# A change to a kernel

A Trainium2 kernel in raw Bass. Each change is traced through the code before it is run; then its result is given, and at the end why.

## The inputs

From the reference program:

~~~python
kernel_name = 'mk_xattn_ffn_d2_seqx_r8_1c0767'
~~~

The reference program's inputs, by name, type and shape:

~~~text
x: float32 [4, 256, 256]
ctx_512: float32 [4, 256, 64]
mask_SxS2_bk1: bool [256, 256]
mask_BxS2_bf0: bool [4, 256]
L0_xattn_W_k: float32 [64, 64]
L0_xattn_b_k: float32 [64]
L0_xattn_ln_gamma: float32 [256]
L0_xattn_ln_beta: float32 [256]
L0_ffn_gate_w: float32 [256, 8]
L0_ffn_w1: float32 [8, 256, 1024]
L0_ffn_b1: float32 [8, 1024]
L0_ffn_w2: float32 [8, 1024, 256]
L0_ffn_b2: float32 [8, 256]
L0_ffn_wd: float32 [8, 256, 32]
L0_ffn_wu: float32 [8, 32, 256]
L0_ffn_sw1: float32 [256, 1024]
L0_ffn_sb1: float32 [1024]
L0_ffn_sw2: float32 [1024, 256]
L0_ffn_sb2: float32 [256]
L0_ffn_swd: float32 [256, 32]
L0_ffn_swu: float32 [32, 256]
L1_xattn_Wq: float32 [64, 64]
L1_xattn_bq: float32 [64]
L1_xattn_Wk: float32 [64, 64]
L1_xattn_bk: float32 [64]
L1_ffn_lut: float32 [16]
L1_ffn_gate_idx: int32 [688, 256]
L1_ffn_up_idx: int32 [688, 256]
L1_ffn_down_idx: int32 [256, 688]
~~~

## The kernel

This version passes the check below. Parts that the changes do not touch are left out, as marked.

~~~python
from contextlib import ExitStack
import concourse.bass as bass
from concourse import mybir
F32 = mybir.dt.float32
F32R = mybir.dt.float32r
BF16 = mybir.dt.bfloat16
I32 = mybir.dt.int32
U32 = mybir.dt.uint32
U8 = mybir.dt.uint8
ALU = mybir.AluOpType
ACT = mybir.ActivationFunctionType
AX = mybir.AxisListType
P = 128
B, S, D = 4, 256, 256
NTOK = B * S
T = NTOK // P
HT = T // 2
DK = D // P
H = 64
E, TOPK, RANK = 8, 2, 32
HID = 1024
CAP = int(NTOK * 1.25 / E)
SLOTS = TOPK * CAP
NF = HID // P
STEPS = NF + 1
UNITS = E + 2
UTOK = NTOK // 2
AHEAD = 6
LAG = 2
RING = 3
INTER, LUTN = 688, 16
NG = -(-INTER // P)
LASTG = INTER - (NG - 1) * P
FULL = INTER - LASTG
GATE0, UP0, BOTH0, DOWN0 = 0, DK * FULL, 2 * DK * FULL, 2 * DK * FULL + DK * P
GRING, GLAG = 4, 3
LUTW = DOWN0 + NG * D
JOBS = E
JW = LUTW // JOBS
JOPS = 21
SHARE = 3
BIG = 1.0e6
LOWEST = -3.4028235e38
CONSTS = 9 + E
TOKEN = D + TOPK
ROW = TOKEN + 1
def program(nc, t):
    xbuf = t["xbuf"]
    ctx = ExitStack()
    with ctx:
        def sb(name, shape, dt=F32):
            return ctx.enter_context(nc.sbuf_tensor(name, shape, dt))
        def sem(name):
            return ctx.enter_context(nc.semaphore(name))
        ident = sb("ident", [P, P])
        before = sb("before", [P, P], BF16)
# ... lines 57 to 130 left out
        hb = [ctx.enter_context(nc.psum_tensor(f"hb{i}", [P, 512], F32)) for i in range(RING)]
        yb = [ctx.enter_context(nc.psum_tensor(f"yb{i}", [P, 512], F32)) for i in range(2)]
        tb = [ctx.enter_context(nc.psum_tensor(f"tb{i}", [P, 512], F32)) for i in range(2)]
        rb = ctx.enter_context(nc.psum_tensor("rb", [P, 512], F32))
# ... lines 135 to 163 left out
        bst_ok = sem("bst_ok")
# ... lines 165 to 204 left out
        mm2 = sem("mm2")
        third_mm = sem("third_mm")
        y_read = sem("y_read")
        shared_read = sem("shared_read")
        lk = sem("lk")
        nmr_ok = sem("nmr_ok")
# ... lines 211 to 222 left out
        def third(pack, src, q):
            return pack[src, :, q * 3 * D:(q + 1) * 3 * D].rearrange("p (s n) -> p s n", n=D)
        def blocks_of(shared):
            return UTOK // P if shared else SLOTS // P
        def hidden(s, shared, turn):
            if shared:
                at = turn * NF * SLOTS + s % RING * UTOK
                return h32[:, at:at + UTOK]
            at = (turn * NF + s) * SLOTS
            return h32[:, at:at + SLOTS]
        def product(r):
            return h32[:, r * 2 * S:r * 2 * S + S]
        def gate_of(r):
            return h32[:, r * 2 * S + S:(r + 1) * 2 * S]
        def u_is(u, n):
            return isinstance(u, int) and u == n
        def exp_rows(which, b):
            if b < 2:
                return sm[:, b, :, :]
            if which == 0:
                return scores[:, 2 * b:2 * b + 2, :]
            return xg[:, b - 2, 0:2, 0:S]
        def columns_of(shared):
            return UTOK if shared else SLOTS
        @block.sync
        def _(sp):
# ... lines 249 to 272 left out
            def refill(u, src, turn):
                for q in range(3):
                    sp.wait_ge(w_lo_ok, (u - 1) * STEPS + 3 * q + 3)
                    sp.dma_start(raw1[:, 3 * q:3 * q + 3, :], third(t["w1pack"], src, q)).then_inc(raw1_in[q], 16)
                if u_is(u, 2):
                    sp.wait_ge(mm2, STEPS)
                elif not u_is(u, 1):
                    sp.wait_ge(third_mm, u - 2)
                for q in range(3):
                    sp.dma_start(raw2[:, turn, 3 * q:3 * q + 3, :], third(t["w2pack"], src, q))\
                        .then_inc(raw2_in[turn][q], 16)
            def load_rows(u, turn, reused=True):
                rows = t["xbuf"][u - 1, :, :]
                sp.wait_ge(scattered, 16 * T * TOPK)
                if u_is(u, 1):
                    sp.wait_ge(sc_mm, B)
                if reused:
                    sp.wait_ge(wsel_ok, u - 2)
                sp.dma_start(xg[:, turn, 0:2, :], rows[0:2 * P, :].rearrange("(c p) d -> p c d", p=P))\
                    .then_inc(xg_in[turn], 16)
                sp.dma_start(xg[0:H, turn, 2, :], rows[2 * P:SLOTS, :]).then_inc(xg_in[turn], 16)
                sp.dma_start(xg[H:P, turn, 2, D:ROW], rows[2 * P:SLOTS, D:ROW]).then_inc(xg_in[turn], 16)
            def keep_x(half):
                ts = slice(HT * half, HT * half + HT)
                rows = t["xacc"][UTOK * half:UTOK * half + UTOK, :]
                sp.dma_start(rows.rearrange("(i p) d -> p i d", p=P), x[:, ts, :]).then_inc(x_kept, 16)
# ... lines 299 to 303 left out
            refill(2, 2, 0)
            sp.wait_ge(shared_read, 2)
            keep_x(0)
            def load_codes(job):
                sp.wait_ge(lk, job * JOPS - JOPS + 4)
                at = slice(job * JW, job * JW + JW) if isinstance(job, int) else bass.ds(job * JW, JW)
                sp.dma_start(idx32[:, :], t["idx"][:, at]).then_inc(idx_in, 16)
# ... lines 311 to 330 left out
        def _(gp):
# ... lines 332 to 365 left out
            done = {"vare": 0}
            def inv_std(stage, b, eps):
                ts = slice(2 * b, 2 * b + 2)
                gp.wait_ge(mv_ok[stage], 2 * b + 2)
                gp.tensor_scalar(vare[:, stage, ts], mv[:, stage, ts, 1], eps, None, ALU.add).then_inc(vare_ok, 1)
                done["vare"] += 1
                gp.wait_ge(vare_ok, done["vare"])
                gp.tensor_tensor(rstd[:, stage, ts], vare[:, stage, ts], minus_half[:, :], ALU.pow)\
                    .then_inc(rstd_ok[stage], 1)
            def split_lo(j, slot):
                gp.wait_ge(w_hi_ok, j + 1)
                gp.tensor_tensor(w_lo[:, slot, :], raw1[:, slot, :], w_hi[:, slot, :].bitcast(F32), ALU.subtract)\
                    .then_inc(w_lo_ok, 1)
            def gain(b):
                gp.wait_ge(sm_in, 2 * b + 2)
                both = exp_rows(0, b)
                gp.tensor_tensor(both, both, gamma[:, :].unsqueeze(1).broadcast_to([P, 2, S]), ALU.mult)\
                    .then_inc(gain_ok, 1)
            for b in range(B):
                inv_std(0, b, 1e-5)
            gp.wait_ge(ln_in, 32)
            for b in range(B):
                inv_std(1, b, S * 1e-6)
                split_lo(b, b)
                gain(b)
            inv_std(2, 0, 1e-5)
            inv_std(2, 1, 1e-5)
            for j in range(4, STEPS - 3):
                split_lo(j, j)
            inv_std(2, 2, 1e-5)
            inv_std(2, 3, 1e-5)
            for j in range(6, STEPS):
                split_lo(j, j)
            gp.wait_ge(xbuf_zero, 16 * E + 16)
            rows = t["xbuf"].rearrange("e s d -> (e s) d")
            def scatter(tile):
                for k in range(TOPK):
                    gp.indirect_dma_start(rows, bass.IndirectOffsetOnAxis(ap=put_i[:, tile, k:k + 1], axis=0),
                                          xn[:, tile, :], None, bounds_check=E * SLOTS - 1, oob_is_err=False)\
                        .then_inc(scattered, 16)
            for half in range(2):
                gp.wait_ge(put_ok, half + 1)
                gp.wait_ge(wtok_ok, half + 1)
                for tile in range(HT * half, HT * half + HT):
                    scatter(tile)
            gp.wait_ge(w_lo_ok, STEPS + SHARE)
            for j in range(STEPS + SHARE, STEPS + AHEAD):
                split_lo(j, j % STEPS)
            acc_third = t["xacc"].rearrange("r (h d) -> (r h) d", d=P)
            def scatter_y(u, turn):
                gp.wait_ge(slot_ok, u)
                if not u_is(u, 1):
                    gp.wait_ge(y_out[0], u * 32 - 32)
                    gp.wait_ge(y_out[1], u * 16 - 16)
                gp.wait_ge(y_read, u * 3)
                gp.wait_ge(x_kept, 32)
                for c in range(2):
                    gp.indirect_dma_start(t["xacc"], bass.IndirectOffsetOnAxis(ap=slot_i[:, turn, c:c + 1], axis=0),
                                          ysb[:, c, :], None, compute_op=ALU.add).then_inc(y_out[0], 16)
                gp.indirect_dma_start(acc_third, bass.IndirectOffsetOnAxis(ap=slot_i[:, turn, 2:3], axis=0),
                                      ysb[:, 2, 0:P], None, compute_op=ALU.add).then_inc(y_out[1], 16)
            def unit(u, turn):
                for s in range(STEPS):
                    split_lo(u * STEPS + s + AHEAD, (s + AHEAD) % STEPS)
                    if s == 2 and not u_is(u, 1):
                        scatter_y(u - 1, 1 - turn)
            for u in range(1, E + 1):
                unit(u, u % 2)
            for s in range(STEPS - AHEAD):
                split_lo((E + 1) * STEPS + s + AHEAD, s + AHEAD)
            scatter_y(E, 0)
            inv_std(3, 0, 1e-5)
            inv_std(3, 1, 1e-5)
            inv_std(4, 0, 1e-5)
            for n in range(B * NG):
                gp.wait_ge(prod_ok, n + 1)
                r = n % GRING
                gp.tensor_tensor(h_lo[:, r, 0:S], product(r), h_hi[:, r, 0:S].bitcast(F32), ALU.subtract)\
                    .then_inc(g_lo_ok, 1)
                if n == 1:
                    inv_std(4, 1, 1e-5)
                elif n == 3:
                    inv_std(3, 2, 1e-5)
                elif n == 4:
                    inv_std(3, 3, 1e-5)
                elif n == 8:
                    inv_std(4, 2, 1e-5)
                elif n == 13:
                    inv_std(4, 3, 1e-5)
        @block.tensor
        def _(pe):
            pe.wait_ge(ctx_in, 32)
            for n in range(2):
                pe.matmul(hb[n][0:H, :], projw[:, 0, :], ctxT[:, n * 512:(n + 1) * 512], start=True, stop=True)\
                    .then_inc(proj_mm, 1)
            pe.wait_ge(consts_ok, CONSTS)
            def transpose_p(b):
                pe.wait_ge(p_ok, 2 * b + 2)
                if b >= 2:
                    pe.wait_ge(pT_sb, b - 1)
                for i in range(2):
                    for k in range(2):
                        mm = pe.transpose(tb[b % 2][:, k * S + i * P:k * S + (i + 1) * P],
                                          xn[:, 2 * b + i, k * P:(k + 1) * P], ident[:, :])
                mm.then_inc(pT_mm, 1)
            def mix(b):
                pe.wait_ge(pT_sb, b + 1)
                pe.wait_ge(proj_sb, 3 + b)
                if b >= 2:
                    pe.wait_ge(outT_sb, b - 1)
                for k in range(2):
                    mm = pe.matmul(yb[b % 2][0:H, 0:S], kv[:, 2 * b + k, :], pT[:, b % 2, k, :],
                                   start=(k == 0), stop=(k == 1))
                mm.then_inc(outT_mm, 1)
            def similar(b):
                pe.wait_ge(outT_sb, b + 1)
                if b == RING:
                    pe.wait_ge(sm_in, 2)
                for i in range(2):
                    mm = pe.matmul(hb[b % RING][:, i * S:(i + 1) * S], outT[:, b % 2, i * P:(i + 1) * P],
                                   kvT[:, b * S:(b + 1) * S], start=True, stop=True)
                mm.then_inc(sim_mm, 1)
            def values(b):
                for j in (2 * b, 2 * b + 1):
                    mm = pe.matmul(hb[2][:, j * H:(j + 1) * H] if b == 0 else rb[:, j * H:(j + 1) * H],
                                   ctxT[:, j * P:(j + 1) * P], projw[:, 0, :], start=True, stop=True)
                mm.then_inc(proj_mm, 1)
            transpose_p(0)
            values(0)
            transpose_p(1)
            mix(0)
            values(1)
            similar(0)
            mix(1)
            transpose_p(2)
            values(2)
            similar(1)
            mix(2)
            transpose_p(3)
            values(3)
# ... lines 506 to 514 left out
            def score(b):
                pe.wait_ge(qk_sb, 4)
                if b == 3:
                    pe.wait_ge(sc_sb, 3)
                for i in range(2):
                    mm = pe.matmul(sc_banks[b][:, i * S:(i + 1) * S], qT[:, b // 2, b % 2, i * P:(i + 1) * P],
                                   kT[:, b * S:(b + 1) * S], start=True, stop=True)
                mm.then_inc(sc_mm, 1)
            score(0)
            score(1)
            def transpose_rows(rows, blocks, width):
                for k in range(DK):
                    for c in range(blocks):
                        n = min(P, width - c * P)
                        mm = pe.transpose(tb[k][:, c * P:c * P + n], rows(c)[0:n, k * P:(k + 1) * P],
                                          ident[0:n, 0:n])
                mm.then_inc(xT_mm, 1)
            def token_rows(half):
                pe.wait_ge(xn_ok, HT * half + HT)
                if half:
                    pe.wait_ge(xT_lo_ok, 1)
                transpose_rows(lambda c: xn[:, HT * half + c, :], HT, UTOK)
            def logits_of(half):
                pe.wait_ge(xT_lo_ok, half + 1)
                for n in range(2 * DK):
                    k, a = n % DK, (xT_hi, xT_lo)[n // DK]
                    mm = pe.matmul(lt_banks[half][:, :], gate_parts[:, k, :], a[:, half, k, :],
                                   start=(n == 0), stop=(n == 3))
                mm.then_inc(logitsT_mm, 1)
            def logits_rows(half):
                pe.wait_ge(logitsT_sb, half + 1)
                for j in range(HT):
                    at = (HT * half + j) * P
                    mm = pe.transpose(ct_banks[half][:, j * 2 * E:(j + 1) * 2 * E], logitsT[:, at:at + P],
                                      ident[0:2 * E, 0:2 * E])
                mm.then_inc(logits_mm, 1)
# ... lines 551 to 566 left out
            def first(g, u, s, shared, turn):
                pe.wait_ge(w_lo_ok, g + 1)
                if not isinstance(g, int) or g >= RING:
                    pe.wait_ge(h32_ok, g - RING + 1)
                n = columns_of(shared)
                terms = [(w, a, k) for k in range(DK) for w, a in ((w_hi, xT_hi), (w_lo, xT_hi), (w_hi, xT_lo))]
                for i, (w, a, k) in enumerate(terms):
                    mm = pe.matmul(hb[s % RING][:, 0:n], w[:, s, k * P:(k + 1) * P], a[:, turn, k, 0:n],
                                   start=(i == 0), stop=(i == len(terms) - 1))
                mm.then_inc(mm1, 1)
            def second(g, s, shared, turn, loads=None):
                if loads is not None and s % 3 == 0:
                    pe.wait_ge(raw2_in[turn][s // 3], loads)
                pe.wait_ge(h32_ok, g + 1)
                for c in range(blocks_of(shared)):
                    rows = slice(c * P, (c + 1) * P)
                    mm = pe.matmul(yb[c // 2][:, (c % 2) * D:(c % 2 + 1) * D],
                                   hidden(s, shared, turn)[:, rows] if s < NF else lowrank[:, rows],
                                   raw2[:, turn, s, :],
                                   start=(s == 0 and c % 2 == 0), stop=(s == STEPS - 1), skip_group_check=True)
                mm.then_inc(mm2, 1)
            def third_block(u, turn):
                if u_is(u, 1):
                    pe.wait_ge(shared_read, 2)
                else:
                    pe.wait_ge(y_read, u * 3 - 3)
                rows = slice(2 * P, SLOTS)
                for s in range(STEPS):
# ... lines 595 to 600 left out
            def unit(u, turn, shared=False, after_shared=False, rows=None):
                pe.wait_ge(xT_lo_ok, u + 2 if not shared or u else 1)
                loads = (u - turn) * 8 + 16
                for s in range(STEPS):
                    g = u * STEPS + s
                    first(g, u, s, shared, turn)
                    if s == LAG + 1:
                        if after_shared:
                            pe.wait_ge(shared_read, 2)
                        elif u_is(u, 0):
                            pe.wait_ge(sc_sb, 2)
                        elif shared:
                            pe.wait_ge(y_read, u * 3 - 3)
                        else:
                            pe.wait_ge(y_read, u * 3 - 4)
                        second(g - s, 0, shared, turn, loads)
                    if s > LAG:
                        second(g - LAG, s - LAG, shared, turn, loads)
                    elif s < LAG and (not isinstance(u, int) or u > 0):
                        second(g - LAG, STEPS + s - LAG, after_shared, 1 - turn)
                        if s == LAG - 1 and not after_shared:
                            third_block(u - 1, 1 - turn)
                    if rows is not None and s == 5:
                        rows(u + 1, 1 - turn)
                    if u_is(u, 0):
                        if s == 0:
                            logits_rows(0)
                            token_rows(1)
                            count(0)
                        elif s == 1:
                            logits_of(1)
                        elif s == 2:
                            logits_rows(1)
                        elif s == 3:
                            count(1)
                        elif s == 4:
                            score(2)
                        elif s == 5:
                            score(3)
            def expert_rows(u, turn):
                pe.wait_ge(xT_lo_ok, u + 1)
                if u_is(u, 1):
                    pe.wait_ge(sc_sb, B)
                if isinstance(u, int):
                    pe.wait_ge(xg_in[turn], 48 * ((u + 1) // 2))
                else:
                    pe.wait_ge(xg_in[turn], (u + turn) * 24)
                transpose_rows(lambda c: xg[:, turn, c, :], 3, SLOTS)
            def shared_rows(u, turn):
                pe.wait_ge(xT_lo_ok, u + 1)
                transpose_rows(lambda c: xn[:, 4 + c, :], 4, UTOK)
# ... lines 652 to 673 left out
            def gate_up(b, f):
                n = b * NG + f
                if n < GRING:
                    if n == GRING - 1:
                        pe.wait_ge(shared_read, 4)
                    pe.wait_ge(h32_ok, UNITS * STEPS)
                else:
# ... lines 681 to 692 left out
            def down(b, f):
                n = b * NG + f
                if n == NG:
                    pe.wait_ge(shared_read, 4)
                if f == 0 and b >= 2:
                    pe.wait_ge(x4_ok, b - 1)
                pe.wait_ge(g_lo_ok, n + 1)
                K = P if f < NG - 1 else LASTG
                for i in range(2):
                    for j, (h, w) in enumerate(((h_hi, gw_hi), (h_lo, gw_hi), (h_hi, gw_lo))):
                        at = DOWN0 + f * D
                        mm = pe.matmul(down_banks[b % 2][:, i * D:(i + 1) * D], h[0:K, n % GRING, i * P:(i + 1) * P],
                                       w[0:K, at:at + D], start=(f == 0 and i == 0 and j == 0),
                                       stop=(f == NG - 1 and j == 2), skip_group_check=True)
                mm.then_inc(down_mm, 1)
            pe.wait_ge(lk, JOBS * JOPS)
            transpose_x3(0)
            for n in range(B * NG + GLAG):
                if n < B * NG:
                    gate_up(n // NG, n % NG)
                if n >= GLAG:
                    down((n - GLAG) // NG, (n - GLAG) % NG)
                if n % NG == 4 and n // NG + 1 < B:
                    transpose_x3(n // NG + 1)
        @block.scalar
        def _(act):
            def copy(dst, src, scale=1.0):
                return act.activation(dst, src, ACT.Copy, scale=scale)
            def pT_copy(b):
                act.wait_ge(pT_mm, b + 1)
                if b >= 2:
                    act.wait_ge(outT_mm, b - 1)
                copy(pT[:, b % 2, :, :], tb[b % 2][:, :].rearrange("p (k s) -> p k s", k=2)).then_inc(pT_sb, 1)
            def outT_copy(b):
                act.wait_ge(outT_mm, b + 1)
                if b >= 2:
                    act.wait_ge(sim_mm, b - 1)
                copy(outT[:, b % 2, :], yb[b % 2][0:H, 0:S]).then_inc(outT_sb, 1)
            def exps(which, b):
                for i in range(2):
                    tile = 2 * b + i
                    act.wait_ge(nmx_ok, 2 * (which * B + b) + i + 1)
                    row = exp_rows(which, b)[:, i, :]
                    act.activation(row, row, ACT.Exp, bias=nmx[:, which, tile:tile + 1],
                                   scale=rstd[:, 3, tile:tile + 1] if which else 1.0, accum_out=esum[:, which, tile:tile + 1]).then_inc(exp_ok, 1)
            def split_hi(j, slot, u):
                act.wait_ge(raw1_in[slot // 3], u * 16 + 16)
                if not isinstance(j, int) or j >= STEPS:
                    act.wait_ge(mm1, j - STEPS + 1)
                copy(w_hi[:, slot, :], raw1[:, slot, :]).then_inc(w_hi_ok, 1)
            def standard_sim(b):
                act.wait_ge(nmr_ok, b + 1)
                for i in range(2):
                    tile = 2 * b + i
                    act.activation(exp_rows(0, b)[:, i, :], hb[b % RING][:, i * S:(i + 1) * S], ACT.Identity,
                                   bias=nmr[:, tile:tile + 1], scale=rstd[:, 1, tile:tile + 1]).then_inc(sm_in, 1)
# ... lines 749 to 755 left out
            def values_copy(b):
                act.wait_ge(proj_mm, 3 + b)
                bank = hb[2] if b == 0 else rb
                copy(kv[:, 2 * b:2 * b + 2, :],
                     bank[:, :].rearrange("p (t h) -> p t h", h=H)[:, 2 * b:2 * b + 2, :]).then_inc(proj_sb, 1)
# ... lines 761 to 773 left out
            standard_sim(1)
            exps(0, 0)
            outT_copy(3)
            split_hi(2, 2, 0)
            standard_sim(2)
            exps(0, 1)
            for n in range(4):
                act.wait_ge(qk_mm, n + 1)
# ... lines 782 to 786 left out
            standard_sim(3)
            exps(0, 2)
            for j in range(4, STEPS - 3):
                split_hi(j, j, 0)
            def score_copy(b):
                act.wait_ge(sc_mm, b + 1)
                copy(scores[:, 2 * b:2 * b + 2, :], sc_banks[b][:, :].rearrange("p (i s) -> p i s", i=2),
                     scale=float(H) ** -0.5).then_inc(sc_sb, 1)
            def rows_hi(count, turn, width):
                act.wait_ge(xT_mm, count)
                for k in range(DK):
                    copy(xT_hi[:, turn, k, 0:width], tb[k][:, 0:width]).then_inc(xT_hi_ok, 1)
            def logits_copy(half):
                act.wait_ge(logitsT_mm, half + 1)
                copy(logitsT[:, half * UTOK:(half + 1) * UTOK], lt_banks[half][0:2 * E, :]).then_inc(logitsT_sb, 1)
            def logits_exp(half):
                ts = slice(HT * half, HT * half + HT)
                act.wait_ge(ldiff_ok, half + 1)
                act.activation(lexp[:, ts, :], ldiff[:, ts, :], ACT.Exp).then_inc(lexp_ok, 1)
            score_copy(0)
            score_copy(1)
            exps(0, 3)
            rows_hi(1, 0, UTOK)
            logits_copy(0)
# ... lines 811 to 815 left out
            def gelu(u, g, s, shared, turn):
                n = columns_of(shared)
                act.wait_ge(mm1, g + 1)
                if shared:
                    if g >= RING:
                        act.wait_ge(mm2, g - RING + 1)
                elif s == 0 and not u_is(u, 1):
                    if u_is(u, 2):
                        act.wait_ge(mm2, STEPS)
                    else:
                        act.wait_ge(third_mm, u - 2)
                elif s == NF:
                    if u_is(u, 1):
                        act.wait_ge(mm2, STEPS)
                    else:
                        act.wait_ge(third_mm, u - 1)
                bank = hb[s % RING]
                if s < NF:
                    expert = 0 if shared else u
                    act.activation(hidden(s, shared, turn), bank[:, 0:n], ACT.Gelu, bias=b1[:, expert, s:s + 1])\
                        .then_inc(h32_ok, 1)
                else:
                    act.activation(lowrank[0:RANK, 0:n], bank[0:RANK, 0:n], ACT.Gelu).then_inc(h32_ok, 1)
            def read_y(u, g, turn):
                act.wait_ge(mm2, g)
                if not isinstance(u, int) or u > 1:
                    act.wait_ge(y_out[0], u * 32 - 32)
                act.wait_ge(wsel_ok, u)
                for c in range(2):
                    copy(ysb[:, c, :], yb[0][:, c * D:(c + 1) * D], scale=wsel[:, turn, c:c + 1]).then_inc(y_read, 1)
                act.wait_ge(third_mm, u)
                if not isinstance(u, int) or u > 1:
                    act.wait_ge(y_out[1], u * 16 - 16)
                copy(ysb[:, 2, 0:P], yb[1][:, 0:P], scale=wsel[:, turn, 2:3]).then_inc(y_read, 1)
            def unit(u, turn, shared=False, after_shared=False, width=0):
                for s in range(STEPS):
                    g = u * STEPS + s
                    gelu(u, g, s, shared, turn)
                    if u_is(u, 0):
                        if s == 1:
                            logits_copy(1)
                        elif s == 2:
                            logits_exp(1)
                        elif s in (5, 6):
                            score_copy(s - 3)
                    if s == 1 and not after_shared and (not isinstance(u, int) or u > 0):
                        read_y(u - 1, u * STEPS, 1 - turn)
                    next_unit = s + AHEAD >= STEPS
                    if not u_is(u, 0 if not next_unit else E + 1):
                        split_hi(g + AHEAD, (s + AHEAD) % STEPS, u + (s + AHEAD) // STEPS)
                    if s == 6 and width:
                        rows_hi(u + 3, 1 - turn, width)
                    if u_is(u, E + 1) and s == 7:
                        exps(1, 0)
            unit(0, 0, shared=True)
            rows_hi(3, 1, SLOTS)
            unit(1, 1, after_shared=True, width=SLOTS)
            with act.Fori(2, E - 1, 2) as u:
                unit(u, 0, width=SLOTS)
                unit(u + 1, 1, width=SLOTS)
            unit(E, 0, width=UTOK)
            unit(E + 1, 1, shared=True)
            def x3T_copy(b):
                act.wait_ge(x3T_mm, b + 1)
                if b >= 2:
                    act.wait_ge(gu_mm, (b - 1) * NG)
                copy(xT_hi[:, b % 2, :, 0:S], tb[b % 2][:, :].rearrange("p (k s) -> p k s", k=DK)).then_inc(x3T_hi, 1)
            x3T_copy(0)
            exps(1, 1)
            for n in range(B * NG):
                b, f = n // NG, n % NG
                if n == 9:
                    exps(1, 2)
                    exps(1, 3)
                act.wait_ge(gu_mm, n + 1)
                bank = ffn_banks[n % GRING]
                if f < NG - 1:
                    act.activation(gate_of(n % GRING), bank[:, 0:S], ACT.Silu).then_inc(silu_ok, 1)
                else:
                    act.activation(gate_of(n % GRING)[0:LASTG, :], bank[H:H + LASTG, 0:S], ACT.Silu).then_inc(silu_ok, 1)
                if f == 4 and b + 1 < B:
                    x3T_copy(b + 1)
        @block.vector
        def _(dve):
            n_bst = {"n": 0}
            n_sm = {"n": 0}
            def stats(stage, tile, src):
                dve.bn_stats(bst[:, tile, :], src).then_inc(bst_ok, 1)
                n_bst["n"] += 1
                dve.wait_ge(bst_ok, n_bst["n"])
                dve.bn_aggr(mv[:, stage, tile, :], bst[:, tile, :]).then_inc(mv_ok[stage], 1)
            def normalise(stage, tile, dst, src, done):
                dve.tensor_scalar(dst, src, mv[:, stage, tile, 0:1], rstd[:, stage, tile:tile + 1],
                                  ALU.subtract, ALU.mult).then_inc(done, 1)
            def own(ins):
                ins.then_inc(sm_step, 1)
                n_sm["n"] += 1
                dve.wait_ge(sm_step, n_sm["n"])
            lut_i = lut[:, :].bitcast(I32)
            low_byte = idx32[:, :].bitcast(U8).rearrange("p (n b) -> p n b", b=4)[:, :, 0]
            def lookup(job, slot):
                A, Q, C, U = (pick[:, i, :] for i in range(4))
                m1, m2, m3 = (bits[:, i, :] for i in range(3))
                at = slice(job * JW, job * JW + JW)
                def mask(m, n):
                    dve.tensor_scalar(m, low_byte, 1 << n, None, ALU.bitwise_and).then_inc(lk, 1)
                def pair(dst, n):
                    dve.tensor_scalar(dst, bit0[:, :], lut_x[:, n:n + 1], lut_i[:, 2 * n:2 * n + 1], ALU.bitwise_and,
                                      ALU.bitwise_xor).then_inc(lk, 1)
                def keep_or(dst, m, src):
                    dve.copy_predicated(dst, m, src).then_inc(lk, 1)
                def done(n):
                    dve.wait_ge(lk, job * JOPS + n)
                if slot == 0:
                    dve.wait_ge(idx_in, 16 * job + 16)
                    dve.tensor_scalar(bit0[:, :], idx32[:, :], 31, 31, ALU.logical_shift_left, ALU.arith_shift_right)\
                        .then_inc(lk, 1)
                    mask(m1, 1)
                elif slot == 1:
                    mask(m2, 2)
                    mask(m3, 3)
                    done(1)
                elif slot == 2:
                    pair(A, 0)
# ... lines 940 to 983 left out
            def first_stats(b):
                dve.wait_ge(x_in[b], 16)
                for tile in (2 * b, 2 * b + 1):
                    stats(0, tile, x[:, tile, :])
            def first_norm(b):
                dve.wait_ge(rstd_ok[0], b + 1)
                for tile in (2 * b, 2 * b + 1):
                    normalise(0, tile, xn[:, tile, 0:D], x[:, tile, :], p_ok)
# ... lines 992 to 1003 left out
            def sim_stats(b):
                dve.wait_ge(sim_mm, b + 1)
                for i in range(2):
                    stats(1, 2 * b + i, hb[b % RING][:, i * S:(i + 1) * S])
            def offsets(b):
                ts = slice(2 * b, 2 * b + 2)
                dve.wait_ge(rstd_ok[1], b + 1)
                dve.scalar_tensor_tensor(out=nmr[:, ts], in0=mv[:, 1, ts, 0], scalar=-1.0,
                                         in1=rstd[:, 1, ts], op0=ALU.mult, op1=ALU.mult).then_inc(nmr_ok, 1)
            def sim_rows(b):
                dve.wait_ge(gain_ok, b + 1)
                for i in range(2):
                    col = slice(2 * b + i, 2 * b + i + 1)
                    row = exp_rows(0, b)[:, i, :]
                    own(dve.tensor_tensor_reduce(row, row, beta[:, :], 1.0, LOWEST, ALU.add, ALU.max, mx[:, 0, col]))
                    dve.tensor_scalar(nmx[:, 0, col], mx[:, 0, col], -1.0, 0.0, ALU.mult, ALU.add).then_inc(nmx_ok, 1)
            def add_probs(which, b, stage, rows=(0, 1)):
                ts = slice(2 * b, 2 * b + 2)
                dve.wait_ge(exp_ok, 2 * (which * B + b) + 2)
                if rows[0] == 0:
                    own(dve.reciprocal(rsum[:, which, ts], esum[:, which, ts]))
                for i in rows:
                    tile = 2 * b + i
                    own(dve.scalar_tensor_tensor(out=x[:, tile, :], in0=exp_rows(which, b)[:, i, :],
                                                 scalar=rsum[:, which, tile:tile + 1], in1=x[:, tile, :],
                                                 op0=ALU.mult, op1=ALU.add))
                    stats(stage, tile, x[:, tile, :])
            def norm_x(stage, b, done):
                dve.wait_ge(rstd_ok[stage], b + 1)
                for tile in (2 * b, 2 * b + 1):
                    normalise(stage, tile, xn[:, tile, 0:D], x[:, tile, :], done)
            def rows_lo(count, turn, width):
                for k in range(DK):
                    dve.wait_ge(xT_hi_ok, (count - 1) * DK + k + 1)
                    ins = dve.tensor_tensor(xT_lo[:, turn, k, 0:width], tb[k][:, 0:width],
                                            xT_hi[:, turn, k, 0:width].bitcast(F32), ALU.subtract)
                ins.then_inc(xT_lo_ok, 1)
# ... lines 1041 to 1049 left out
            sim_rows(1)
            add_probs(0, 0, 2)
            sim_stats(3)
            offsets(3)
            sim_rows(2)
            add_probs(0, 1, 2)
            norm_x(2, 0, xn_ok)
            sim_rows(3)
            norm_x(2, 1, xn_ok)
            add_probs(0, 2, 2)
            rows_lo(1, 0, UTOK)
            add_probs(0, 3, 2)
            norm_x(2, 2, xn_ok)
            norm_x(2, 3, xn_ok)
            n_rt = {"n": 0}
            def rts(ins):
                ins.then_inc(rt, 1)
                n_rt["n"] += 1
            def rt_wait():
                dve.wait_ge(rt, n_rt["n"])
# ... lines 1070 to 1093 left out
                for k in range(TOPK):
                    rts(dve.tensor_scalar(base[:, ts, k:k + 1], topf[:, ts, k:k + 1], float(SLOTS), float(k * CAP),
                                          ALU.mult, ALU.add))
            def route(half):
                ts = slice(HT * half, HT * half + HT)
                dve.wait_ge(lexp_ok, half + 1)
                rts(dve.tensor_reduce(lrs[:, ts], lexp[:, ts, 0:E], AX.X, ALU.add))
                dve.wait_ge(counts_mm, half + 1)
                dve.wait_ge(onehot_ok, half + 1)
                rts(dve.tensor_tensor(poh[:, ts, :, :], onehot[:, ts, :, :],
                                      counts[half].rearrange("p (t k e) -> p t k e", t=HT, k=TOPK), ALU.mult))
                rt_wait()
                rts(dve.reciprocal(lrs[:, ts], lrs[:, ts]))
                rts(dve.tensor_reduce(pos[:, ts, :], poh[:, ts, :, :], AX.X, ALU.add))
                rt_wait()
                dve.tensor_tensor(xn[:, ts, D:TOKEN], lexp[:, ts, E:E + TOPK],
                                  lrs[:, ts].unsqueeze(2).broadcast_to([P, HT, TOPK]), ALU.mult).then_inc(wtok_ok, 1)
                rts(dve.tensor_scalar(over[:, ts, :], pos[:, ts, :], float(CAP), BIG, ALU.is_ge, ALU.mult))
                rts(dve.tensor_tensor(put_f[:, ts, :], pos[:, ts, :], base[:, ts, :], ALU.add))
                rt_wait()
                rts(dve.tensor_tensor(put_f[:, ts, :], put_f[:, ts, :], over[:, ts, :], ALU.add))
                rt_wait()
                dve.tensor_copy(put_i[:, ts, :], put_f[:, ts, :]).then_inc(put_ok, 1)
            choose(0)
            route(0)
            rows_lo(2, 1, UTOK)
            def build_mask(b):
                tiles = slice(2 * b, 2 * b + 2)
                dve.wait_ge(mask_in, 32)
                own(dve.tensor_tensor(mask_add[:, tiles, :], mask_u8[:, :, :],
                                      pad_u8[:, b, :].unsqueeze(1).broadcast_to([P, 2, S]), ALU.max))
                own(dve.tensor_reduce(dead[:, tiles], mask_add[:, tiles, :], AX.X, ALU.min))
                own(dve.tensor_scalar(mask_add[:, tiles, :], mask_add[:, tiles, :], -1.0e36, None, ALU.mult))
            def dead_rows():
                own(dve.tensor_scalar(dead[:, :], dead[:, :], 3.0e38, 1.0e10, ALU.mult, ALU.mult))
                own(dve.tensor_tensor(dead[:, :], dead[:, :], dead[:, :], ALU.subtract))
            def weights_of(u, turn):
                if not isinstance(u, int) or u > 1:
                    dve.wait_ge(y_read, u * 3 - 6)
                    dve.wait_ge(wsel_ok, u - 1)
                dve.wait_ge(xg_in[turn], u * 24 + 24 if turn else u * 24)
                dve.tensor_tensor(wrow[:, :, :], xg[:, turn, :, D:TOKEN], round_of[:, :, :], ALU.mult).then_inc(wr_ok, 1)
                if not u_is(u, 1) and not u_is(u, 2):
                    dve.wait_ge(y_out[0], u * 32 - 64)
                    dve.wait_ge(y_out[1], u * 16 - 32)
                dve.tensor_scalar(slot_i[:, turn, 0:2], xg[:, turn, 0:2, TOKEN], 1.0, None, ALU.subtract)
                dve.tensor_scalar(slot_i[:, turn, 2:3], xg[:, turn, 2, TOKEN:ROW], 2.0, third_at[:, 0:1], ALU.mult,
                                  ALU.add).then_inc(slot_ok, 1)
                dve.wait_ge(wr_ok, u)
                dve.tensor_reduce(wsel[:, turn, :], wrow[:, :, :], AX.X, ALU.add).then_inc(wsel_ok, 1)
            def unit(u, turn, shared=False, after_shared=False, width=0, extra=None):
                for s in range(STEPS):
                    if s == 6 and u_is(u, E + 1):
                        combined(0)
                        attend(0)
                    if s == 1 and after_shared:
                        add_shared(0)
                    if s == 6 and width:
                        rows_lo(u + 3, 1 - turn, width)
                        if width == SLOTS:
                            weights_of(u + 1, 1 - turn)
                    if extra is not None:
                        extra(s)
            def add_shared(half):
                dve.wait_ge(mm2, STEPS if half == 0 else UNITS * STEPS)
                for i in range(2):
                    ts = slice(4 * half + 2 * i, 4 * half + 2 * i + 2)
                    dve.scalar_tensor_tensor(out=x[:, ts, :], in0=yb[i][:, :].rearrange("p (c d) -> p c d", c=2),
                                             scalar=0.2, in1=x[:, ts, :], op0=ALU.mult, op1=ALU.add)\
                        .then_inc(shared_read, 1)
            def combined(b):
                dve.wait_ge(x_back[b], 16)
                for tile in (2 * b, 2 * b + 1):
                    stats(3, tile, x[:, tile, :])
            def attend(b):
                for i in range(2):
                    tile = 2 * b + i
                    own(dve.scalar_tensor_tensor(out=exp_rows(1, b)[:, i, :], in0=x[:, tile, :],
                                                 scalar=mv[:, 3, tile, 0:1], in1=scores[:, tile, :],
                                                 op0=ALU.subtract, op1=ALU.mult))
                ts = slice(2 * b, 2 * b + 2)
                for i in range(2):
                    col = slice(2 * b + i, 2 * b + i + 1)
                    row = exp_rows(1, b)[:, i, :]
                    own(dve.tensor_tensor_reduce(row, row, mask_add[:, 2 * b + i, :], 1.0, LOWEST, ALU.add, ALU.max,
                                                 mx[:, 1, col]))
                    own(dve.tensor_scalar(mx[:, 1, col], mx[:, 1, col], -1.0, dead[:, col], ALU.mult, ALU.add))
                dve.wait_ge(rstd_ok[3], b + 1)
                dve.tensor_tensor(nmx[:, 1, ts], mx[:, 1, ts], rstd[:, 3, ts], ALU.mult).then_inc(nmx_ok, 2)
            def w_lo_share(s):
                if STEPS - AHEAD <= s < STEPS - AHEAD + SHARE:
                    j = s + AHEAD
                    dve.wait_ge(w_hi_ok, j + 1)
                    dve.wait_ge(w_lo_ok, j)
                    dve.tensor_tensor(w_lo[:, j % STEPS, :], raw1[:, j % STEPS, :],
                                      w_hi[:, j % STEPS, :].bitcast(F32), ALU.subtract).then_inc(w_lo_ok, 1)
            def unit0_extra(s):
                w_lo_share(s)
                if s == 1:
                    choose(1)
                elif s == 2:
                    route(1)
            def codes_of(job):
                def extra(s):
                    lookup(job, 2 * s)
                    lookup(job, 2 * s + 1)
                return extra
            def tail(s):
                if s < B:
                    build_mask(s)
                if s == B:
                    dead_rows()
                if s == 7:
                    combined(1)
                    add_probs(1, 0, 4)
            unit(0, 0, shared=True, extra=unit0_extra)
            rows_lo(3, 1, SLOTS)
            weights_of(1, 1)
            unit(1, 1, after_shared=True, width=SLOTS, extra=codes_of(0))
            for u in range(2, E):
                unit(u, u % 2, width=SLOTS, extra=codes_of(u - 1))
            unit(E, 0, width=UTOK, extra=codes_of(E - 1))
            dve.wait_ge(shared_read, 2)
            unit(E + 1, 1, shared=True, extra=tail)
            norm_x(4, 0, x3n_ok)
            attend(1)
            def x3T_split(b):
                dve.wait_ge(x3T_hi, b + 1)
                dve.tensor_tensor(xT_lo[:, b % 2, :, 0:S], tb[b % 2][:, :].rearrange("p (k s) -> p k s", k=DK),
                                  xT_hi[:, b % 2, :, 0:S].bitcast(F32), ALU.subtract).then_inc(x3T_lo, 1)
            def finish(b):
                dve.wait_ge(down_mm, (b + 1) * NG)
                ts = slice(2 * b, 2 * b + 2)
                dve.tensor_tensor(x[:, ts, :], x[:, ts, :], down_banks[b % 2][:, :].rearrange("p (c d) -> p c d", c=2),
                                  ALU.add).then_inc(x4_ok, 1)
            x3T_split(0)
            for later in range(2, B):
                dve.wait_ge(x_back[later], 16)
            add_shared(1)
            for n in range(B * NG):
                b, f = n // NG, n % NG
                r = n % GRING
                dve.wait_ge(silu_ok, n + 1)
                if n >= GRING:
                    dve.wait_ge(down_mm, n - GRING + 1)
                K = P if f < NG - 1 else LASTG
                up = ffn_banks[r][0:K, S:2 * S] if f < NG - 1 else ffn_banks[r][0:K, 0:S]
                dve.tensor_tensor(h_hi[0:K, r, 0:S], gate_of(r)[0:K, :], up, ALU.mult)
                dve.tensor_tensor(product(r)[0:K, :], gate_of(r)[0:K, :], up, ALU.mult).then_inc(prod_ok, 1)
                if n == 0:
                    add_probs(1, 1, 4, (0,))
                elif n == 1:
                    add_probs(1, 1, 4, (1,))
                elif n == 2:
                    norm_x(4, 1, x3n_ok)
                elif n == 3:
                    dve.wait_ge(shared_read, 4)
                    combined(2)
                elif n == 4:
                    combined(3)
                elif n == 5:
                    attend(2)
                elif n == 6:
                    attend(3)
                elif n == 8:
                    add_probs(1, 2, 4)
                elif n == 9:
                    norm_x(4, 2, x3n_ok)
                elif n == 12:
                    add_probs(1, 3, 4, (0,))
                elif n == 13:
                    add_probs(1, 3, 4, (1,))
                elif n == 15:
                    norm_x(4, 3, x3n_ok)
                if f == 4 and b + 1 < B:
                    x3T_split(b + 1)
                if f == 3 and b > 0:
                    finish(b - 1)
            finish(B - 1)
def kernel(**inputs):
    import numpy as np
    import concourse.bacc as bacc
    from concourse.bass_utils import run_bass_kernel_spmd
    def arr(name):
        return np.ascontiguousarray(inputs[name])
    def lanes(a, n=P):
        return np.ascontiguousarray(np.broadcast_to(a, (n, *a.shape)))
    def stream(w1, w2, wd, wu, b2):
        first = w1.reshape(DK, P, NF, P).transpose(1, 2, 0, 3).reshape(P, NF, DK * P)
        second = w2.reshape(NF, P, D).transpose(1, 0, 2)
        low = np.concatenate([wd] * (P // RANK), axis=1).reshape(DK, P, P).transpose(1, 0, 2).reshape(P, 1, DK * P)
        up = np.concatenate([wu, wu, b2[None, :], np.zeros((P - 2 * RANK - 1, D), w1.dtype)])[:, None, :]
        return (np.concatenate([first, low], axis=1).reshape(P, STEPS * D),
                np.concatenate([second, up], axis=1).reshape(P, STEPS * D))
    ffn = {n: arr("L0_ffn_" + n) for n in
           ("w1", "b1", "w2", "b2", "wd", "wu", "sw1", "sb1", "sw2", "sb2", "swd", "swu", "gate_w")}
    units = [stream(ffn["sw1"], ffn["sw2"], ffn["swd"], ffn["swu"], ffn["sb2"])]\
        + [stream(*(ffn[n][e] for n in ("w1", "w2", "wd", "wu", "b2"))) for e in range(E)]
    w1pack, w2pack = (np.stack([pair[n] for pair in units]) for n in range(2))
    b1 = np.concatenate([ffn["sb1"][None, :], ffn["b1"]]).reshape(E + 1, NF, P).transpose(2, 0, 1)
    one = np.ones((1, NTOK), np.float32)
    ctxT = np.concatenate([arr("ctx_512").reshape(NTOK, H).T, one])
    projw = np.stack([np.concatenate([arr(w).T, arr(b)[None, :]]) for w, b in
                      (("L0_xattn_W_k", "L0_xattn_b_k"), ("L1_xattn_Wq", "L1_xattn_bq"), ("L1_xattn_Wk", "L1_xattn_bk"))],
                     axis=1)
    gate, up, down = (arr("L1_ffn_" + n + "_idx") for n in ("gate", "up", "down"))
    down_t = np.concatenate([down.T, np.zeros((NG * P - INTER, D), down.dtype)])
    cols = [a.T.reshape(DK, P, INTER).transpose(1, 0, 2) for a in (gate, up)]
    gap = np.zeros((P, DK, H - LASTG), gate.dtype)
    both = np.concatenate([cols[1][:, :, FULL:], gap, cols[0][:, :, FULL:], gap], axis=2)
    idx = np.concatenate([a[:, :, 0:FULL].reshape(P, DK * FULL) for a in cols] + [both.reshape(P, DK * P)]
                         + [down_t.reshape(NG, P, D).transpose(1, 0, 2).reshape(P, NG * D)], axis=1)
    arrays = {
        "x": arr("x"), "ctxT": ctxT, "projw": projw,
        "gamma": lanes(arr("L0_xattn_ln_gamma")), "beta": lanes(arr("L0_xattn_ln_beta")),
        "gate_w": ffn["gate_w"], "b1": b1, "w1pack": w1pack, "w2pack": w2pack,
        "idx": idx, "lut": lanes(arr("L1_ffn_lut")),
        "mask": arr("mask_SxS2_bk1"), "pad": lanes(arr("mask_BxS2_bf0")),
    }
    arrays = {n + "_dram": np.ascontiguousarray(a) for n, a in arrays.items()}
    nc = bacc.Bacc("TRN2", target_bir_lowering=False, num_devices=1)
    tensors = {n[:-5]: nc.dram_tensor(n, a.shape, mybir.dt.from_np(a.dtype), kind="ExternalInput").ap()
               for n, a in arrays.items()}
    tensors["xbuf"] = nc.dram_tensor("xbuf_dram", (E, SLOTS, ROW), F32).ap()
    tensors["xacc"] = nc.dram_tensor("xacc_dram", (NTOK + SLOTS, D), F32).ap()
    tensors["out"] = nc.dram_tensor("out_dram", (B, S, D), F32, kind="ExternalOutput").ap()
# ... lines 1320 to 1322 left out
~~~

## The check

Each version is built for the chip and then run in the instruction-level simulator with its race detector on. The run must end, and the outputs must be finite and agree with the reference within bounds. A version can fail by a data race, a semaphore race, a deadlock, NaN or inf, wrong values, a read of memory that it has not written, or a refusal by the build. The simulator fills memory that was never written with NaN and refuses most reads of bytes that still belong to an earlier tile. The race detector takes semaphore waits and drains, with what follows from them, as order. Queue order serves between TensorE's matmuls and transposes, except in the row-tile case below; on another engine it does not order a compute instruction's write after an earlier compute instruction's read, whatever the distance. It also counts as data races, when nothing orders them, two engines on one PSUM bank and 32-partition quadrant, reads included; two matmuls from different row tiles of one tiling mode into one bank and quadrant; and two Pool instructions in which different Q7 cores both read or both write the same 16 partitions, the cores being counted from each operand's start partition. A wait on an engine's compute instruction covers its earlier compute instructions. Most reads of SBUF or PSUM bytes last written under another tensor's name are refused, padding included.

## Change 1, to the kernel above

~~~diff
--- before.py
+++ after.py
@@ -417,11 +417,12 @@
                 if not u_is(u, 1):
                     gp.wait_ge(y_out[0], u * 32 - 32)
                     gp.wait_ge(y_out[1], u * 16 - 16)
-                gp.wait_ge(y_read, u * 3)
+                gp.wait_ge(y_read, u * 3 - 1)
                 gp.wait_ge(x_kept, 32)
                 for c in range(2):
                     gp.indirect_dma_start(t["xacc"], bass.IndirectOffsetOnAxis(ap=slot_i[:, turn, c:c + 1], axis=0),
                                           ysb[:, c, :], None, compute_op=ALU.add).then_inc(y_out[0], 16)
+                gp.wait_ge(y_read, u * 3)
                 gp.indirect_dma_start(acc_third, bass.IndirectOffsetOnAxis(ap=slot_i[:, turn, 2:3], axis=0),
                                       ysb[:, 2, 0:P], None, compute_op=ALU.add).then_inc(y_out[1], 16)
             def unit(u, turn):
@@ -431,26 +432,26 @@
                         scatter_y(u - 1, 1 - turn)
             for u in range(1, E + 1):
                 unit(u, u % 2)
-            for s in range(STEPS - AHEAD):
+            split_lo((E + 1) * STEPS + AHEAD, AHEAD)
+            scatter_y(E, 0)
+            for s in range(1, STEPS - AHEAD):
                 split_lo((E + 1) * STEPS + s + AHEAD, s + AHEAD)
-            scatter_y(E, 0)
             inv_std(3, 0, 1e-5)
             inv_std(3, 1, 1e-5)
             inv_std(4, 0, 1e-5)
+            inv_std(3, 2, 1e-5)
             for n in range(B * NG):
                 gp.wait_ge(prod_ok, n + 1)
                 r = n % GRING
                 gp.tensor_tensor(h_lo[:, r, 0:S], product(r), h_hi[:, r, 0:S].bitcast(F32), ALU.subtract)\
                     .then_inc(g_lo_ok, 1)
-                if n == 1:
+                if n == 0:
                     inv_std(4, 1, 1e-5)
-                elif n == 3:
-                    inv_std(3, 2, 1e-5)
-                elif n == 4:
+                elif n == 2:
                     inv_std(3, 3, 1e-5)
+                elif n == 5:
+                    inv_std(4, 2, 1e-5)
                 elif n == 8:
-                    inv_std(4, 2, 1e-5)
-                elif n == 13:
                     inv_std(4, 3, 1e-5)
         @block.tensor
         def _(pe):
@@ -865,8 +866,9 @@
                         split_hi(g + AHEAD, (s + AHEAD) % STEPS, u + (s + AHEAD) // STEPS)
                     if s == 6 and width:
                         rows_hi(u + 3, 1 - turn, width)
-                    if u_is(u, E + 1) and s == 7:
+                    if u_is(u, E + 1) and s == 6:
                         exps(1, 0)
+                        exps(1, 1)
             unit(0, 0, shared=True)
             rows_hi(3, 1, SLOTS)
             unit(1, 1, after_shared=True, width=SLOTS)
@@ -881,10 +883,9 @@
                     act.wait_ge(gu_mm, (b - 1) * NG)
                 copy(xT_hi[:, b % 2, :, 0:S], tb[b % 2][:, :].rearrange("p (k s) -> p k s", k=DK)).then_inc(x3T_hi, 1)
             x3T_copy(0)
-            exps(1, 1)
             for n in range(B * NG):
                 b, f = n // NG, n % NG
-                if n == 9:
+                if n == 5:
                     exps(1, 2)
                     exps(1, 3)
                 act.wait_ge(gu_mm, n + 1)
@@ -1143,9 +1144,9 @@
                 dve.tensor_reduce(wsel[:, turn, :], wrow[:, :, :], AX.X, ALU.add).then_inc(wsel_ok, 1)
             def unit(u, turn, shared=False, after_shared=False, width=0, extra=None):
                 for s in range(STEPS):
-                    if s == 6 and u_is(u, E + 1):
-                        combined(0)
-                        attend(0)
+                    if s in (5, 6) and u_is(u, E + 1):
+                        combined(s - 5)
+                        attend(s - 5)
                     if s == 1 and after_shared:
                         add_shared(0)
                     if s == 6 and width:
@@ -1204,7 +1205,6 @@
                 if s == B:
                     dead_rows()
                 if s == 7:
-                    combined(1)
                     add_probs(1, 0, 4)
             unit(0, 0, shared=True, extra=unit0_extra)
             rows_lo(3, 1, SLOTS)
@@ -1216,7 +1216,7 @@
             dve.wait_ge(shared_read, 2)
             unit(E + 1, 1, shared=True, extra=tail)
             norm_x(4, 0, x3n_ok)
-            attend(1)
+            add_probs(1, 1, 4, (0,))
             def x3T_split(b):
                 dve.wait_ge(x3T_hi, b + 1)
                 dve.tensor_tensor(xT_lo[:, b % 2, :, 0:S], tb[b % 2][:, :].rearrange("p (k s) -> p k s", k=DK),
@@ -1226,10 +1226,12 @@
                 ts = slice(2 * b, 2 * b + 2)
                 dve.tensor_tensor(x[:, ts, :], x[:, ts, :], down_banks[b % 2][:, :].rearrange("p (c d) -> p c d", c=2),
                                   ALU.add).then_inc(x4_ok, 1)
-            x3T_split(0)
             for later in range(2, B):
                 dve.wait_ge(x_back[later], 16)
             add_shared(1)
+            x3T_split(0)
+            dve.wait_ge(shared_read, 4)
+            combined(2)
             for n in range(B * NG):
                 b, f = n // NG, n % NG
                 r = n % GRING
@@ -1241,29 +1243,22 @@
                 dve.tensor_tensor(h_hi[0:K, r, 0:S], gate_of(r)[0:K, :], up, ALU.mult)
                 dve.tensor_tensor(product(r)[0:K, :], gate_of(r)[0:K, :], up, ALU.mult).then_inc(prod_ok, 1)
                 if n == 0:
-                    add_probs(1, 1, 4, (0,))
+                    add_probs(1, 1, 4, (1,))
                 elif n == 1:
-                    add_probs(1, 1, 4, (1,))
+                    attend(2)
                 elif n == 2:
                     norm_x(4, 1, x3n_ok)
+                    combined(3)
                 elif n == 3:
-                    dve.wait_ge(shared_read, 4)
-                    combined(2)
-                elif n == 4:
-                    combined(3)
+                    attend(3)
                 elif n == 5:
-                    attend(2)
-                elif n == 6:
-                    attend(3)
+                    add_probs(1, 2, 4)
+                elif n == 7:
+                    add_probs(1, 3, 4, (0,))
                 elif n == 8:
-                    add_probs(1, 2, 4)
-                elif n == 9:
+                    add_probs(1, 3, 4, (1,))
                     norm_x(4, 2, x3n_ok)
-                elif n == 12:
-                    add_probs(1, 3, 4, (0,))
-                elif n == 13:
-                    add_probs(1, 3, 4, (1,))
-                elif n == 15:
+                elif n == 11:
                     norm_x(4, 3, x3n_ok)
                 if f == 4 and b + 1 < B:
                     x3T_split(b + 1)
~~~

### Trace

1. Hunks in order.
 - `scatter_y`: the `y_read` wait becomes `u * 3 - 1` for two scatters from `ysb[:, 0:2]`; `u * 3` now stands before the third.
 - Pool tail: `scatter_y(E, 0)` moves after the first of three last `split_lo`; `inv_std(3, 2)` goes before the loop, and (4,1), (3,3), (4,2), (4,3) move to n = 0, 2, 5, 8.
 - ScalarE: `exps(1, 0)` and `exps(1, 1)` run at s = 6 of unit E+1; `exps(1, 2)` and `exps(1, 3)` run at n = 5.
 - VectorE: `combined`/`attend` of 0 and 1 run at s = 5 and 6. `x3T_split(0)` follows `add_shared(1)`, and `combined(2)` precedes the loop. `add_probs`, `attend` and `norm_x` move earlier.

2. Does `y_read >= 3u - 1` prove blocks 0 and 1 written? `read_y` on ScalarE increments twice for `ysb[:, c, :]`, then once for `ysb[:, 2, 0:P]` after `third_mm`. For u = 1 the wait is 2, for u = 5 it is 14, for u = 8 it is 23. ScalarE is the only incrementer, and the Trainium skill's TensorE page calls its queue strict FIFO, so the third copy of u cannot stand in for an earlier one. The third scatter waits for 3, 15, 24. Reuse of `ysb` is still held by the `y_out` waits in `read_y`. The destination relation among the three scatters is unchanged: no completion wait stood between them earlier either. An expert's slots name distinct tokens, and `acc_third` uses its own slot column.

3. Can Pool stall at `scatter_y(8)` with two `split_lo` undone? The last pieces are j = 87, 88, 89. `split_lo(87)` needs `w_hi_ok` 88, made by ScalarE at s = 0 of unit 9. The scatter needs `read_y(8)`, which ScalarE runs at s = 1, after `mm2` 81 and `third_mm` 8. TensorE issues those at its s = 1, after `first(81)` and `first(82)`, needing `w_lo_ok` 82 and 83. Pieces 88 and 89 are first needed at s = 7 and 8. ScalarE issues `split_hi(88)` after `read_y`, so no cycle forms.

4. VectorE at s = 5: are the mask and `dead` complete? `tail` builds masks at s = 0..3 and `dead_rows()` at s = 4, each through `own`, whose wait follows the write. `attend(0)` at s = 5 reads them after that. The body of s = 5 precedes `extra(5)`, which does nothing.

5. Does `attend` read `mv` too soon after `combined`? In `stats`, the second tile's `bst_ok` wait covers the first tile's `bn_aggr`, an earlier instruction of the same engine. The first `own` in `attend` covers the second tile's before its use. This holds at s = 5 and 6. `attend(2)` at n = 1 follows `own` waits at n = 0; `attend(3)` at n = 3 has the same internal cover after `combined(3)`.

6. Can ScalarE's earlier block at s = 6 stop the unit? `exps(1, 0)` needs `nmx_ok` 9 and 10, and `exps(1, 1)` needs 11 and 12. VectorE gives 8 + 2 + 2 after `rstd_ok[3]` 1 and 2. Pool gives those through `inv_std(3, 0)` and `inv_std(3, 1)`, needing `mv_ok[3]` 2 and 4 from `combined(0)` and `combined(1)`. Only `x_back[0]` and `x_back[1]` precede those. Their SyncE waits fall in the omitted lines; the scatters feeding `xacc` are all issued by then. `inv_std(4, 0)` comes later on Pool and needs `add_probs(1, 0, 4)` at s = 7, after `attend(1)`. ScalarE then runs gelu 7 and 8, giving `mm2` 90.

7. Pre-loop order on VectorE: `norm_x(4, 0)` needs `rstd_ok[4]` 1; Pool does (4,0) before (3,2). `add_probs(1, 1, 4, (0,))` needs `exp_ok` 12, given at s = 6, and takes the reciprocal for both rows. `add_shared(1)` waits `mm2` 90, which depends on nothing from `x3T_split(0)`. `shared_read` 4 is then waited for before `combined(2)` reads `x`. `inv_std(3, 2)` before Pool's loop needs `mv_ok[3]` 6, which that `combined(2)` gives before any product.

8. Loop, first trips.
 - n = 0: Pool's (4,1) needs `mv_ok[4]` 4; `add_probs(1, 1, 4, (1,))` follows product 0.
 - n = 1: `attend(2)` needs `rstd_ok[3]` 3, given before Pool's loop.
 - n = 2: `norm_x(4, 1)` needs `rstd_ok[4]` 2, given at Pool's n = 0; then `combined(3)` yields `mv_ok[3]` 8, and Pool's n = 2 supplies (3,3).
 - n = 3: `attend(3)` needs `rstd_ok[3]` 4. It closes.

9. Middle and late trips.
 - ScalarE n = 5 needs `nmx_ok` 16 from VectorE n = 3, whose `silu_ok` 4 is already given.
 - VectorE n = 4 needs ScalarE's `x3T_copy(1)`, issued at the end of n = 4, before those exponentials.
 - VectorE n = 5 needs `exp_ok` 14; Pool n = 5 then takes `mv_ok[4]` 6.
 - n = 7 and 8 use `exp_ok` 16. `norm_x(4, 2)` at n = 8 needs `rstd_ok[4]` 3 from Pool n = 5.
 - Pool n = 8 needs `mv_ok[4]` 8, signalled at VectorE n = 8; n = 11 takes `rstd_ok[4]` 4.
 - TensorE transposes at n = 4, 10, 16 follow norms at 2, 8, 11.
 - The last trip, n = 23, has no moved statistics. `transpose_x3` and `gate_up` are partly left out, so their own waits are not restated.

10. Is any buffer reused too early? `attend(2)` and `attend(3)` write `xg[:, 0:2, 0:2, 0:S]`; the expert transposes of `xg` precede `mm2` 90 on TensorE, which VectorE awaited in `add_shared(1)`. The `weights_of` reads use columns from D on. `sm` was last read by `add_probs(0, ...)` through `own`. Stage 4's `bn_stats` rewrites `bst` only after stage 3's `bn_aggr`, ordered through `rstd_ok[3]` in `attend`.

11. PSUM: `x3T_split(0)` still waits `x3T_hi` 1 before reading `tb[0]`, after ScalarE's read. `add_shared(1)` reads `yb`; the visible `shared_read` 4 waits in `gate_up` at n = 3 and `down` at n = 6 remain. The other moved work reads no PSUM.

12. No fault emerges. The riskiest new access is the early scatter of `ysb[:, 0:2]`, closed by `gp.wait_ge(y_read, u * 3 - 1)` after two ordered copies. The riskiest ordering is Pool's `inv_std(3, 2)` before its loop, closed by VectorE's pre-loop `combined(2)`. Hidden waits on `x_back` leave a small residual doubt. The forecast is a pass.

Verdict before the run: it passes the check (chance of passing: 88 in 100).

### Result

The version passed the check. It also gave the right result on a Trainium2 chip.

## Why change 1 passed

A near version failed with a data race:

~~~text
RaceCondition: Single-core race (core 0)
READ(x) without proper synchronization with prior op WRITE(x) which is DVE instruction #437, but this READ is only synchronized with DVE instructions through #435.
Prior Instruction I-3734 : DVE TensorScalarPtr wait:S[mm2]>=90 out=[dt.float32@x_set+1024:[[2048, 128], [1, 512]]] in=[dt.float32@yb0_set:[[512, 128], [1, 512]], 0.2, dt.float32@x_set+1024:[[2048, 128], [1, 512]]] op0=AluOpType.mult reverse0=False op1=AluOpType.add reverse1=False apply_transpose=False is_tensor_scalar_addr=False is_scalar_tensor_tensor=True is_tensor_tensor_scan=False negate_second_output=False  update:S[shared_read]++1
[cut]
~~~

From that version to this one:

~~~diff
--- before.py
+++ after.py
@@ -1231,4 +1231,5 @@
             add_shared(1)
             x3T_split(0)
+            dve.wait_ge(shared_read, 4)
             combined(2)
             for n in range(B * NG):
~~~

The place most easily broken is the read of `x` moved ahead of the product loop. `add_shared(1)` writes tiles 4 to 7 of `x`; `combined(2)` reads tiles 4 and 5 with `bn_stats`, on the same engine.

`dve.wait_ge(shared_read, 4)` holds it: `add_shared(0)` and `add_shared(1)` give two increments each, so 4 proves both late writes complete. It also covers `combined(3)` at n = 2. The old kernel carried the same wait at n == 3, before `combined(2)`.

The near version lacks only that line. Its message names the write I-3734, output `x_set+1024`, 512 elements: tiles 4 and 5, the first write of `add_shared(1)`. The reader is cut from the message; it is likely the first `bn_stats` of `combined(2)`. It was synchronized only through DVE #435, while the write is #437.

The deciding rule is the check's: queue position on VectorE is not completion, so a wait or an explicit drain must order the read. The Trainium skill's VectorE page agrees that the DRAIN does not make a same-engine read-after-write safe. It also measured that one intervening DVE op removes the stale read, and `x3T_split(0)` intervenes here, so harm to the near version on a chip is unclear and not run.

The trace in hindsight. Step 7 decided it: "`shared_read` 4 is then waited for before `combined(2)` reads `x`". Step 12 ranked the early scatter and Pool's `inv_std(3, 2)` as riskiest, while the near run failed at step 7's wait.

Step 6 has a false word: "Only `x_back[0]` and `x_back[1]` precede those." VectorE also meets `mask_in` 32 in `build_mask` at s = 0 to 3 and `shared_read` 2 before the unit, and `attend(0)`'s `rstd_ok[3]` 1 before `combined(1)`. All were met in the passing run.

Step 6 rested on left-out SyncE lines for `x_back`, and step 9 on partly left-out `transpose_x3` and `gate_up`. The pass settles those doubts for the check, and the chip result for that run.

To carry over. When statistics on VectorE are moved closer to the VectorE instruction that writes their input, check that a wait that covers that write, or an explicit drain, still stands between them.
